# A change to a kernel

A Trainium2 kernel in raw Bass. Each change is traced through the code before it is run; then its result is given, and at the end why.

## The inputs

From the reference program:

~~~python
kernel_name = 'mk_recurrent_d1_jaxref_r4_8e75fa'
~~~

The reference program's inputs, by name, type and shape:

~~~text
L0_attn_x: float32 [8, 1024, 256]
L0_attn_Wq: float32 [256, 256]
L0_attn_Wk: float32 [256, 256]
L0_attn_Wv: float32 [256, 256]
L0_attn_Wo: float32 [256, 256]
L0_attn_rel_emb: float32 [32, 16]
L0_ffn_router_weight: float32 [8, 256]
L0_ffn_gate_up_proj: float32 [8, 512, 256]
L0_ffn_down_proj: float32 [8, 256, 256]
~~~

## The kernel

This version passes the check below. Parts that the changes do not touch are left out, as marked.

~~~python
from contextlib import ExitStack
import concourse.bass as bass
from concourse import mybir
F32 = mybir.dt.float32
BF16 = mybir.dt.bfloat16
I32 = mybir.dt.int32
U32 = mybir.dt.uint32
ALU = mybir.AluOpType
ACT = mybir.ActivationFunctionType
AX = mybir.AxisListType
P = 128
B, S, D = 8, 1024, 256
H, HD = 16, 16
G = 4
NG = H // G
T = S // P
NT = B * T
KD = D // P
E, F = 8, 256
NU = B * NG
EPS = 1e-5
BIG = 1.0e30
LOWEST = -3.0e38
NBUCKET = 32
NREL = 2 * P + P
QCAP = B * S
NX = 2 * B * S // P + E
DUMMY = E * QCAP
NROW = DUMMY + E * P
QTERM = (0, 0, 0, 1, 1, 2)
KTERM = (0, 1, 2, 0, 1, 0)
NTERM = len(QTERM)
KROWS = NTERM * HD
MROWS = 3
def phase_a(nc, x, cst, xs, xT_dram, slots_dram, dl_dram, fvec_dram, frow_dram, tab, unused):
    with ExitStack() as ctx:
        def sb(name, shape, dt=F32):
            return ctx.enter_context(nc.sbuf_tensor("a_" + name, shape, dt))
        def sem(name):
            return ctx.enter_context(nc.semaphore("a_" + name))
        ps = ctx.enter_context(nc.psum_tensor("a_ps", [P, 8, 512], F32))
# ... lines 42 to 117 left out
        CST = 16 * 7
# ... lines 119 to 125 left out
            def load(blk, j):
                sp.dma_start(xb[:, j], x[bass.ds(blk * S, S), :].rearrange("(t p) d -> p t d", p=P)
                             ).then_inc(x_loaded[j], 16)
            def store(blk, j):
                sp.wait_ge(xT_ready, blk * 4 + 4)
                sp.dma_start(xT_dram[bass.ds(blk, 1)].rearrange("o p k s -> (o p) k s"),
                             xT[:, j]).then_inc(xT_stored[j], 16)
                sp.wait_ge(slot_ready, blk + 1)
                sp.dma_start(slots_dram[bass.ds(blk, 1)].rearrange("o p s -> (o p) s"),
                             slot[:, j]).then_inc(slot_stored[j], 16)
                sp.dma_start(dl_dram[bass.ds(blk, 1)].rearrange("o p s -> (o p) s"),
                             dl[:, j]).then_inc(slot_stored[j], 16)
# ... lines 138 to 160 left out
        def _(pool):
            nc.gpsimd.memset(zero[:], 0.0).then_inc(zero_ready, 1)
            nc.gpsimd.iota(pcol[:], [[0, 1]], channel_multiplier=1,
                           allow_small_or_imprecise_dtypes=True).then_inc(iota_ready, 1)
            nc.gpsimd.iota(tnum[:], [[1, NX]], channel_multiplier=0,
                           allow_small_or_imprecise_dtypes=True).then_inc(iota_ready, 1)
            def scatter(blk, j):
                pool.wait_ge(xn_ready, blk * T + T)
                pool.wait_ge(slot_ready, blk + 1)
                pool.sem_inc(ppassed, 1)
                for c in range(2):
                    for t in range(T):
                        nc.gpsimd.indirect_dma_start(
                            xs[:, :], bass.IndirectOffsetOnAxis(ap=slot[:, j, c * T + t:c * T + t + 1], axis=0),
                            xn[:, j, t, :], None).then_inc(scattered[j], 16)
# ... lines 176 to 188 left out
        def _(act):
            def block_(i, j):
                blk = i * 2 + j
                act.wait_ge(var_ready, blk + 1)
                nc.scalar.activation(sd[:], var[:], ACT.Sqrt).then_inc(sd_ready, 1)
                if not isinstance(i, int):
                    act.wait_ge(xT_stored[j], i * 16)
                for c in range(4):
                    act.wait_ge(xnT_psum, blk * 4 + c + 1)
                    nc.scalar.copy(xT[:, j, :, c * 256:(c + 1) * 256],
                                   ps[:, c % 2, :].rearrange("p (k s) -> p k s", k=KD)
                                   ).then_inc(xT_ready, 1)
# ... lines 201 to 206 left out
        def _(v):
            n = [0]
            V = nc.vector
            def seq(ins):
                ins.then_inc(dve, 1)
                n[0] += 1
                v.wait_ge(dve, base[0] + n[0])
                return ins
# ... lines 215 to 222 left out
            def block_(i, j):
# ... lines 224 to 241 left out
                seq(V.tensor_tensor(rstd[:], r0[:], r3[:], ALU.mult))
                if not isinstance(i, int):
                    v.wait_ge(scattered[j], i * (16 * 2 * T))
                    v.wait_ge(xnT_psum, blk * 4 - 4)
# ... lines 246 to 252 left out
                for c, src in ((0, lg), (1, lg2)):
                    if c == 1:
                        seq(V.scalar_tensor_tensor(out=lg2[:], in0=hot[:, 0], scalar=LOWEST,
                                                   in1=lg[:], op0=ALU.mult, op1=ALU.add))
                    seq(V.tensor_reduce(top[:, c, :], src[:], AX.X, ALU.max))
                    seq(V.tensor_tensor(eq[:], src[:], top[:, c, :].unsqueeze(2).to_broadcast([P, T, E]),
                                        ALU.is_equal))
                    seq(V.tensor_tensor(eq[:], eq[:], rev[:], ALU.mult))
                    seq(V.tensor_reduce(code[:], eq[:], AX.X, ALU.max))
                    seq(V.tensor_tensor(hot[:, c], rev[:], code[:].unsqueeze(2).to_broadcast([P, T, E]),
                                        ALU.is_equal))
                seq(V.tensor_tensor(both[:], hot[:, 0], hot[:, 1], ALU.add))
                for t in range(T):
                    ins = V.tensor_tensor(acum[:, t + 1, :], acum[:, t, :], both[:, t, :], ALU.add)
                    if t < T - 1:
                        seq(ins)
                    else:
                        ins.then_inc(acum_ready, 1)
                v.wait_ge(pos_psum, blk + 1)
# ... lines 272 to 275 left out
                seq(V.tensor_copy(acum[:, 0, :], acum[:, T, :]))
                if not isinstance(i, int):
                    v.wait_ge(slot_stored[j], i * 32)
                for c in range(2):
# ... lines 280 to 286 left out
            start = 4
            per = first - start
            with v.Fori(1, B // 2) as i:
                n[0] = 0
                base[0] = i * per + start
                for j in range(2):
                    block_(i, j)
            assert n[0] == per
            n[0] = 0
            base[0] = start + per * (B // 2)
            v.wait_ge(cnt_psum, 1)
            v.wait_ge(iota_ready, 2)
# ... lines 299 to 325 left out
        def _(pe):
            M = nc.tensor
            pe.wait_ge(cst_loaded, CST)
            pe.wait_ge(dve, 4)
            M.matmul(ps[0:H, 4, 0:NREL], rel[:], fone[:, 0, :], start=True, stop=True)
            M.matmul(ps[0:H, 5, 0:NREL], rel[:], fone[:, 1, :], start=True, stop=True).then_inc(f_psum, 1)
            def block_(i, j):
                blk = i * 2 + j
                past = not isinstance(blk, int) or blk >= 1
                for c in range(4):
                    pe.wait_ge(xn_ready, blk * T + 2 * c + 2)
                    if past or c >= 2:
                        pe.wait_ge(xT_ready, blk * 4 + c - 1)
                    for k in range(KD):
# ... lines 340 to 355 left out
                M.matmul(ps[:, 3, 0:T * E], lower[:], both[:].rearrange("p t e -> p (t e)"),
                         start=True, stop=False)
                M.matmul(ps[:, 3, 0:T * E], ones[:], acum[:, 0:T, :].rearrange("p t e -> p (t e)"),
                         start=False, stop=True).then_inc(pos_psum, 1)
            for j in range(2):
                block_(0, j)
# ... lines 362 to 364 left out
            pe.wait_ge(pos_read, B)
            M.matmul(ps[:, 3, 0:E], ones[:], acum[:, T, :], start=True, stop=True).then_inc(cnt_psum, 1)
def phase_b(nc, cst, xs, ys, tab):
    U = 4
    with ExitStack() as ctx:
        def sb(name, shape, dt=F32):
            return ctx.enter_context(nc.sbuf_tensor("b_" + name, shape, dt))
        def sem(name):
            return ctx.enter_context(nc.semaphore("b_" + name))
        ps = ctx.enter_context(nc.psum_tensor("b_ps", [P, 8, 512], F32))
# ... lines 375 to 397 left out
        y_stored = [sem(f"y_stored{n}") for n in range(2)]
        def fixed(t):
            return isinstance(t, int)
        def loop(eng, body):
            for j in range(U):
                body(0, j)
            with eng.Fori(1, NX // U - 1) as i:
                for j in range(U):
                    body(i, j)
            for j in range(U):
                body(NX // U - 1, j)
        block = ctx.enter_context(nc.Block())
        @block.sync
        def _(sp):
            sp.dma_start(ident[:], cst["ident"]).then_inc(w_loaded, 16)
            sp.dma_start(wgu[:], cst["wgu"]).then_inc(w_loaded, 16)
            sp.dma_start(wd[:], cst["wd"]).then_inc(w_loaded, 16)
            def body(i, j):
                t = i * U + j
                if not fixed(t) or t >= U:
                    sp.wait_ge(xT_psum, t - U + 1)
                row = nc.sync.value_load(tab[0:1, 0, bass.ds(t, 1)], min_val=0, max_val=NROW - P)
                sp.dma_start(xt[:, j, :], xs[bass.ds(row, P), :]).then_inc(x_loaded[j], 16)
            loop(sp, body)
        @block.gpsimd
        def _(pool):
            def body(i, j):
                t = i * U + j
                pool.wait_ge(y_ready, t + 1)
                pool.dma_start(ys[bass.ds(t * P, P), :], y[:, j % 2, :]).then_inc(y_stored[j % 2], 16)
            loop(pool, body)
            for n in range(2):
                pool.wait_ge(y_stored[n], 16 * (NX // 2))
        @block.tensor
        def _(pe):
            M = nc.tensor
            pe.wait_ge(w_loaded, 48)
            def transpose_x(i, jj):
                t, j = i * U + jj, jj % U
                pe.wait_ge(x_loaded[j], (i + jj // U) * 16 + 16)
                if not fixed(t) or t >= 2:
                    pe.wait_ge(xT_ready, t - 1)
                for k in range(KD):
                    ins = M.transpose(xt_ps[:, j % 2, k * P:(k + 1) * P], xt[:, j, k * P:(k + 1) * P], ident[:])
                ins.then_inc(xT_psum, 1)
            def gate_up(t, j, e):
                pe.wait_ge(xT_ready, t + 1)
                if not fixed(t) or t >= 2:
                    pe.wait_ge(h_ready, t - 1)
                for k in range(KD):
                    ins = M.matmul(gu_ps[:, j % 2, :], xT[:, j % 2, k, :],
                                   wgu[:, bass.ds(e, 1), k, :].rearrange("p o n -> p (o n)"),
                                   start=(k == 0), stop=(k == KD - 1))
                ins.then_inc(gu_psum, 1)
            def transpose_h(t, j):
                pe.wait_ge(h_ready, t + 1)
                if not fixed(t) or t >= 2:
                    pe.wait_ge(hT_ready, t - 1)
                for k in range(KD):
                    ins = M.transpose(ht_ps[:, j % 2, k * P:(k + 1) * P], h[:, j % 2, k * P:(k + 1) * P], ident[:])
                ins.then_inc(hT_psum, 1)
            def down(t, j, e):
                pe.wait_ge(hT_ready, t + 1)
                if not fixed(t) or t >= 2:
                    pe.wait_ge(y_ready, t - 1)
                for k in range(KD):
                    ins = M.matmul(y_ps[:, j % 2, 0:D], hT[:, j % 2, k, :],
                                   wd[:, bass.ds(e, 1), k, :].rearrange("p o n -> p (o n)"),
                                   start=(k == 0), stop=(k == KD - 1))
                ins.then_inc(y_psum, 1)
            def expert(t):
                return nc.tensor.value_load(tab[0:1, 1, bass.ds(t, 1)], min_val=0, max_val=E - 1)
            def body(i, j):
                t = i * U + j
                if not fixed(t) or t < NX - 1:
                    transpose_x(i, j + 1)
                gate_up(t, j, expert(t))
                if not fixed(t) or t >= 1:
                    transpose_h(t - 1, (j - 1) % U)
                if not fixed(t) or t >= 2:
                    down(t - 2, (j - 2) % U, expert(t - 2))
            transpose_x(0, 0)
# ... lines 480 to 484 left out
        def _(act):
            def copy_x(t, j):
                act.wait_ge(xT_psum, t + 1)
                if not fixed(t) or t >= 2:
                    act.wait_ge(gu_psum, t - 1)
                nc.scalar.copy(xT[:, j % 2].rearrange("p k s -> p (k s)"),
                               xt_ps[:, j % 2, 0:D]).then_inc(xT_ready, 1)
            def tanh(t, j):
                act.wait_ge(gu_psum, t + 1)
                if not fixed(t) or t >= 2:
                    act.wait_ge(ga_ready, t - 1)
                nc.scalar.activation(th[:, j % 2, :], gu_ps[:, j % 2, 0:F], ACT.Tanh,
                                     scale=0.5).then_inc(th_ready, 1)
            def copy_h(t, j):
                act.wait_ge(hT_psum, t + 1)
                if not fixed(t) or t >= 2:
                    act.wait_ge(y_psum, t - 1)
                nc.scalar.copy(hT[:, j % 2].rearrange("p k s -> p (k s)"),
                               ht_ps[:, j % 2, 0:F]).then_inc(hT_ready, 1)
            def body(i, j):
                t = i * U + j
                if not fixed(t) or t < NX - 1:
                    copy_x(t + 1, (j + 1) % U)
                tanh(t, j)
                if not fixed(t) or t >= 1:
                    copy_h(t - 1, (j - 1) % U)
            copy_x(0, 0)
# ... lines 512 to 514 left out
        def _(v):
            V = nc.vector
            def swiglu(t, j):
                v.wait_ge(th_ready, t + 1)
                V.scalar_tensor_tensor(out=ga[:, j % 2, :], in0=th[:, j % 2, :], scalar=1.0,
                                       in1=gu_ps[:, j % 2, 0:F], op0=ALU.add, op1=ALU.mult).then_inc(ga_ready, 1)
                v.wait_ge(ga_ready, t + 1)
                if not fixed(t) or t >= 2:
                    v.wait_ge(hT_psum, t - 1)
                V.tensor_tensor(h[:, j % 2, :], gu_ps[:, j % 2, F:2 * F], ga[:, j % 2, :],
                                ALU.mult).then_inc(h_ready, 1)
            def copy_y(i, jj):
                t, j = i * U + jj, jj % U
                v.wait_ge(y_psum, t + 1)
                if not fixed(t) or t >= 2:
                    v.wait_ge(y_stored[j % 2], (i * (U // 2) + jj // 2) * 16)
                V.tensor_copy(y[:, j % 2, :], y_ps[:, j % 2, 0:D]).then_inc(y_ready, 1)
            def body(i, j):
                t = i * U + j
                swiglu(t, j)
                if not fixed(t) or t >= 2:
                    copy_y(i, j - 2)
            loop(v, body)
            copy_y(NX // U, -2)
            copy_y(NX // U, -1)
def phase_c(nc, cst, xT_dram, frow_dram, part_dram, ctx_dram):
    with ExitStack() as ctx:
        def sb(name, shape, dt=F32):
            return ctx.enter_context(nc.sbuf_tensor("c_" + name, shape, dt))
        def sem(name):
            return ctx.enter_context(nc.semaphore("c_" + name))
        ps = ctx.enter_context(nc.psum_tensor("c_ps", [P, 8, 512], F32))
        NS = 3
        st_ps = [ps[:, n, :] for n in range(NS)]
        o_ps = ps[:, 3:5].rearrange("p b n -> p (b n)")
        NR = 3
        ring = [ps[:, 5 + n, :] for n in range(NR)]
        PS = 2 * G
        ident = sb("ident", [P, P])
# ... lines 554 to 567 left out
        rest = sb("rest", [P, S])
        mp = sb("mp", [P, G * T, 3])
        mx = sb("mx", [P, G * T])
        mpart = [sb(f"mpart{n}", [G * T, P], BF16) for n in range(3)]
        mr = sb("mr", [G * T, P])
        prob = sb("prob", [P, PS, S])
        oT = sb("oT", [P, S])
        rs = sb("rs", [P, T * G])
        cn = sb("cn", [P, 2, T, G * HD])
        w_loaded = sem("w_loaded")
        bias_loaded = sem("bias_loaded")
        kones = sem("kones")
        vones = sem("vones")
        mp_set = sem("mp_set")
        passed = sem("passed")
        x_loaded = sem("x_loaded")
        ring_full = sem("ring_full")
        qkf_ready = sem("qkf_ready")
        v_ready = sem("v_ready")
        rope_step = sem("rope_step")
        qk_ready = sem("qk_ready")
        p0_ready = sem("p0_ready")
        flat_ready = sem("flat_ready")
        rest_ready = sem("rest_ready")
        p1_ready = sem("p1_ready")
        p2_ready = sem("p2_ready")
        part_stored = sem("part_stored")
        stack_loaded = [sem(f"stack_loaded{n}") for n in range(2)]
        max_done = sem("max_done")
        mx_ready = sem("mx_ready")
        mr_ready = sem("mr_ready")
        m_ready = sem("m_ready")
        m_loaded = sem("m_loaded")
        st_full = sem("st_full")
        biased = sem("biased")
        exped = sem("exped")
        pv_done = sem("pv_done")
        oT_ready = sem("oT_ready")
        o_ready = sem("o_ready")
        rs_ready = sem("rs_ready")
        cn_ready = sem("cn_ready")
        cn_stored = [sem(f"cn_stored{n}") for n in range(2)]
        NW = 4
        NSTACK = 6
        def max_items():
            out = []
            for qt in range(T):
                last = (qt + 1) * P
                near = min(last, 512)
                per = 512 // near
                for h0 in range(0, G, per):
                    out.append(("near", qt, h0, per, last - near, near))
                far = last - near
                if far:
                    per = 512 // far if far <= 256 else 1
                    for h0 in range(0, G, per):
                        out.append(("far", qt, h0, per, 0, far))
            return out
        MAXI = max_items()
        NMAX = len(MAXI)
        PROJ = [("proj", p) for p in range(T // 2)]
        QKT = [("qkT", c) for c in range(2)]
        PIECES = [(kt, h, c, min(S - kt * P, c + 512))
                  for kt in range(T) for h in range(G) for c in range(0, S - kt * P, 512)]
        NP = len(PIECES)
        UPTO = [sum(1 for p in PIECES if p[0] <= kt) for kt in range(T)]
        assert NP % NS == 0
        PV = [(kt, max(kt * P, c), c + 512) for kt in range(T) for c in (0, 512) if kt * P < c + 512]
        NPV = len(PV)
        PV_UPTO = [sum(1 for p in PV if p[0] <= kt) for kt in range(T)]
        def cost(it):
            if it[0] == "proj":
                return 1280, 0
            if it[0] == "qkT":
                return 450, 0
            if it[0] == "mT":
                return 100, 500
            kind, qt, h0, per, k0, keys = it
            wn = min(2 * P, keys)
            far = 90 + per * (keys - wn) if keys > wn else 0
            return 216, per * (70 + wn) + far if kind == "near" else 90 + per * keys
        LEAD = 7
        QKT_AT, PROJ_AT = 10, 20
        START = -3
        def plan(u):
            fixed = isinstance(u, int)
            maxi = [] if fixed and not -1 <= u < NU - 1 else list(MAXI)
            qkt = [] if fixed and not -2 <= u < NU - 2 else list(QKT)
            proj = [] if fixed and not -3 <= u < NU - 3 else list(PROJ)
            mT = [("mT",)] if maxi else []
            out = []
            if fixed and u < 0:
                return ([("ring", it) for it in qkt] + [("p1", c) for _, c in qkt]
                        + [("ring", it) for it in maxi[:8] + proj + maxi[8:] + mT])
            spent = [0, 0]
            own = []
            for kt in range(T):
                for h in range(G):
                    own += [("piece", q, p) for q, p in enumerate(PIECES) if p[:2] == (kt, h)]
                    if kt and h in (1, 2):
                        own += [("pv", *p) for p in [p for p in PV if p[0] == kt - 1][h - 1:h]]
            def own_cost(st):
                if st[0] == "pv":
                    return 1.67 * (st[3] - st[2]) + 20, 0
                kt, h, c, e = st[2]
                return 0.42 * (e - c), 0 if c else 70 + min(2 * P, e)
            total = [sum(own_cost(st)[e] for st in own)
                     + sum(cost(it)[e] for it in maxi + qkt + proj + mT) for e in range(2)]
            def spend(c):
                for e in range(2):
                    spent[e] += c[e] / max(total[e], 1)
            def emit(items):
                it = items.pop(0)
                out.append(("ring", it))
                spend(cost(it))
            before = {2: "last", 5: "back", 7: "norm"}
            for n in range(LEAD + 1):
                if n in before and (not fixed or u >= 1):
                    out.append((before[n],))
                if maxi and n < LEAD:
                    emit(maxi)
            second = []
            for n, st in enumerate(own):
                out.append(st)
                spend(own_cost(st))
                if second and n >= second[0]:
                    out += [("p1", 0), ("p1", 1)]
                    second = []
                while True:
                    if qkt and n >= QKT_AT:
                        emit(qkt)
                        second = [n + 4]
                    elif maxi and spent[1] <= spent[0]:
                        emit(maxi)
                        if not maxi:
                            break
                    elif mT and not maxi:
                        emit(mT)
                    elif proj and n >= PROJ_AT and spent[1] > spent[0]:
                        emit(proj)
                    else:
                        break
            for items in (maxi, mT, proj):
                while items:
                    emit(items)
            return out
        plans = {u: plan(u) for u in [*range(START, 1), 1, NU - 3, NU - 2, NU - 1]}
        def plan_of(u):
            return plans[u if isinstance(u, int) and u in plans else 1]
        def ring_of(u):
            return [st[1] for st in plan_of(u) if st[0] == "ring"]
        NI = len(ring_of(1))
        assert NI % NR == 0 and all(len(ring_of(u)) == NI for u in (-1, 0, 1))
        NFILL = sum(len(ring_of(u)) for u in range(START, -1))
        def ring_no(u, r):
            if isinstance(u, int) and u < -1:
                return sum(len(ring_of(w)) for w in range(START, u)) + r
            short = NI - len(ring_of(NU - 3)) if isinstance(u, int) and u == NU - 2 else 0
            return u * NI + (NI + NFILL - short + r)
        def bank_no(u, r):
            return ring_no(u if isinstance(u, int) else 1, r) % NR
        def run(eng, body):
            for u in range(START, NG):
                body(u, u // NG, u % NG)
            with eng.Fori(1, B - 1) as i:
                for j in range(NG):
                    body(i * NG + j, i, j)
            for j in range(NG):
                body(NU - NG + j, B - 1, j)
        def steps(u):
            r = 0
            for st in plan_of(u):
                if st[0] == "ring":
                    st = (*st, r)
                    r += 1
                yield st
        def later(u, n):
            return not isinstance(u, int) or u >= n
        block = ctx.enter_context(nc.Block())
        @block.sync
        def _(sp):
            def load_x(b):
                if later(b, 1):
                    sp.wait_ge(v_ready, b * NG * (T // 2))
                sp.dma_start(xT[:], xT_dram[bass.ds(b, 1)].rearrange("o p k s -> (o p) k s")
                             ).then_inc(x_loaded, 16)
            def load_stacks(u, j):
                for n, ready in enumerate((p0_ready, p1_ready, p2_ready)):
                    sp.wait_ge(ready, u * 2 + 2)
                    sp.dma_start(part_dram[n], part[n][:]).then_inc(part_stored, 16)
                sp.wait_ge(part_stored, u * 48 + 48)
                half = G * HD * S
                for stack, terms, at in ((qst, QTERM, 0), (kst, KTERM, half)):
                    t = 0
                    while t < NTERM:
                        step = terms[t + 1] - terms[t] if t + 1 < NTERM else 0
                        n = 1
                        while step >= 0 and t + n < NTERM and terms[t + n] - terms[t + n - 1] == step:
                            n += 1
                        src = bass.AP(tensor=part_dram.tensor, offset=terms[t] * 2 * half + at,
                                      ap=[[step * 2 * half, n], [G * S, HD], [1, G * S]])
                        sp.dma_start(stack[t * HD:(t + n) * HD, j % NG].rearrange("p h s -> p (h s)"),
                                     src).then_inc(stack_loaded[j % 2], 16)
                        t += n
            def load_m(u, j):
                sp.wait_ge(m_ready, u * 3 + 3)
                for n in range(3):
                    sp.dma_start(qst[KROWS + n:KROWS + n + 1, j % NG, :, :].rearrange("o h (q i) -> o (h q) i", i=P),
                                 mpart[n][:]).then_inc(m_loaded, 16)
            def store(u, j, b):
                sp.wait_ge(cn_ready, u + 1)
                sp.dma_start(ctx_dram[bass.ds(b * S, S), j * G * HD:(j + 1) * G * HD]
                             .rearrange("(t p) d -> p t d", p=P), cn[:, j % 2]).then_inc(cn_stored[j % 2], 16)
            load_x(0)
            for dst, name in ((wqkv, "wqkv"), (ident, "ident"), (cos, "cos"), (sin, "sin")):
                sp.dma_start(dst[:], cst[name]).then_inc(w_loaded, 16)
            def body(u, i, j):
                items = ring_of(u)
                if later(u, 1):
                    store(u - 1, (j - 1) % NG, i if j else i - 1)
                if QKT[0] in items:
                    if later(u, -1):
                        sp.wait_ge(stack_loaded[(j + 1) % 2], (i * 2 + (j + 1) // 2 + 1) * 16 * NSTACK)
                    load_stacks(u + 2, (j + 2) % NG)
                if MAXI[0] in items:
                    load_m(u + 1, (j + 1) % NG)
                if j == 0 and not (isinstance(i, int) and i == B - 1):
                    load_x(i + 1)
            run(sp, body)
            store(NU - 1, NG - 1, B - 1)
            for n in range(2):
                sp.wait_ge(cn_stored[n], 16 * (NU // 2))
        @block.tensor
        def _(pe):
            M = nc.tensor
            def take(u, r):
                k = 0
                if r >= NR:
                    it = ring_of(u)[r - NR]
                elif isinstance(u, int) and u == START:
                    return
                else:
                    prev = ring_of(u - 1) if isinstance(u, int) else ring_of(1)
                    it, k = prev[len(prev) - NR + r], -1
                if it[0] == "proj":
                    pe.wait_ge(v_ready, (u + (3 + k)) * (T // 2) + (it[1] + 1))
                elif it[0] == "qkT":
                    pe.wait_ge(flat_ready, (u + (2 + k)) * 2 + (it[1] + 1))
                elif it[0] == "mT":
                    pe.wait_ge(mr_ready, (u + (1 + k)) + 1)
                else:
                    pe.wait_ge(max_done, (u + (1 + k)) * NMAX + (MAXI.index(it) + 1))
            def proj(i, j, p, bank):
                if p == 0 and j % NG == 0:
                    pe.wait_ge(x_loaded, (i + j // NG) * 16 + 16)
                for t in range(2):
                    for k in range(KD):
                        ins = M.matmul(bank[:, t * 256:t * 256 + 3 * G * HD],
                                       xT[:, k, (2 * p + t) * P:(2 * p + t + 1) * P],
                                       wqkv[:, k, j % NG, :], start=(k == 0), stop=(k == KD - 1))
                ins.then_inc(ring_full, 1)
            def qkT(u, c, bank):
                pe.wait_ge(qk_ready, u * 2 + c + 1)
                for t in range(4):
                    ins = M.transpose(bank[:, t * P:(t + 1) * P], qk[:, 4 * c + t, :], ident[:])
                ins.then_inc(ring_full, 1)
            def maxi(u, i, j, it, bank):
                if it == MAXI[0]:
                    pe.wait_ge(stack_loaded[j % 2], (i * 2 + (j // 2 + 1)) * (16 * NSTACK))
                kind, qt, h0, per, k0, keys = it
                for h in range(h0, h0 + per):
                    c = (h - h0) * keys
                    ins = M.matmul(bank[:, c:c + keys], qst[0:KROWS, j % NG, h, qt * P:(qt + 1) * P],
                                   kst[0:KROWS, j % NG, h, k0:k0 + keys], start=True, stop=True)
                ins.then_inc(ring_full, 1)
            def mT(u, bank):
                pe.wait_ge(mx_ready, u + 1)
                M.transpose(bank[0:G * T, 0:P], mx[:], ident[:]).then_inc(ring_full, 1)
            def piece(u, j, q, kt, h, c, e):
                if q == 0:
                    pe.wait_ge(m_loaded, u * 48 + 48)
                if later(u, 1) or q >= NS:
                    pe.wait_ge(exped, u * NP + q - NS + 1)
                M.matmul(st_ps[q % NS][:, 0:e - c], kst[0:KROWS + MROWS, j, h, kt * P:(kt + 1) * P],
                         qst[0:KROWS + MROWS, j, h, kt * P + c:kt * P + e],
                         start=True, stop=True).then_inc(st_full, 1)
            def pv(u, g, kt, c0, c1):
                pe.wait_ge(exped, u * NP + UPTO[kt])
                if kt == 0 and c0 == 0 and later(u, 1):
                    pe.wait_ge(cn_ready, u)
                for h in range(G):
                    ins = M.matmul(o_ps[32 * h:32 * h + 32, c0:c1], vst[:, g, kt, h, :],
                                   prob[:, (kt * G + h) % PS, c0 - kt * P:c1 - kt * P],
                                   start=(kt == 0), stop=(kt == (3 if c1 == 512 else T - 1)))
                ins.then_inc(pv_done, 1)
            def back(u):
                pe.wait_ge(oT_ready, u + 1)
                for t in range(T):
                    ins = M.transpose(o_ps[:, t * P:(t + 1) * P], oT[:, t * P:(t + 1) * P], ident[:])
                ins.then_inc(o_ready, 1)
            def body(u, i, j):
                for st in steps(u):
                    if st[0] == "piece":
                        piece(u, j, st[1], *st[2])
                    elif st[0] == "pv":
                        pv(u, j, *st[1:])
                    elif st[0] == "last":
                        pv(u - 1, (j - 1) % NG, *PV[-1])
                    elif st[0] == "back":
                        back(u - 1)
                    elif st[0] == "ring":
                        it, r = st[1:]
                        bank = ring[bank_no(u, r)]
                        take(u, r)
                        if it[0] == "proj":
                            proj(i, j + 3, it[1], bank)
                        elif it[0] == "qkT":
                            qkT(u + 2, it[1], bank)
                        elif it[0] == "mT":
                            mT(u + 1, bank)
                        else:
                            maxi(u + 1, i, j + 1, it, bank)
            pe.wait_ge(w_loaded, 16 * NW)
            pe.wait_ge(kones, 1)
            pe.wait_ge(vones, 2)
            run(pe, body)
            pv(NU - 1, NG - 1, *PV[-1])
            back(NU - 1)
        @block.vector
        def _(v):
            V = nc.vector
# ... lines 899 to 901 left out
            v.wait_ge(bias_loaded, 16 * 2 * H)
            def maxi(u, j, it, bank):
                kind, qt, h0, per, k0, keys = it
                bank = bank[:, 0:per * keys].rearrange("p (h k) -> p h k", h=per)
                out = mp[:].rearrange("p (h q) n -> p h q n", h=G)[:, h0:h0 + per, qt, :]
                if kind == "near":
                    wn = min(2 * P, keys)
                    if keys > wn:
                        V.tensor_reduce(out[:, :, 1], bank[:, :, 0:keys - wn], AX.X, ALU.max)
                    else:
                        v.sem_inc(passed, 1)
                    for h in range(per):
                        ins = V.tensor_tensor_reduce(
                            out=bank[:, h, keys - wn:keys], in0=bank[:, h, keys - wn:keys],
                            in1=biasT[:, (j % NG) * G + h0 + h, 2 * P - wn:2 * P],
                            scale=1.0, scalar=LOWEST, op0=ALU.add, op1=ALU.max,
                            accum_out=out[:, h, 0:1])
                else:
                    ins = V.tensor_reduce(out[:, :, 2], bank, AX.X, ALU.max)
                ins.then_inc(max_done, 1)
                if it == MAXI[-1]:
                    v.wait_ge(max_done, u * NMAX + NMAX)
                    V.tensor_reduce(mx[:], mp[:], AX.X, ALU.max).then_inc(mx_ready, 1)
            def mT(u, bank):
                if later(u, 1):
                    v.wait_ge(m_loaded, u * 48)
                src = bank[0:G * T, 0:P]
                V.tensor_scalar(mpart[0][:], src, -1.0, None, ALU.mult).then_inc(m_ready, 1)
                v.wait_ge(m_ready, u * 3 + 1)
                V.scalar_tensor_tensor(out=mr[:], in0=src, scalar=-1.0, in1=mpart[0][:], op0=ALU.mult,
                                       op1=ALU.subtract).then_inc(mr_ready, 1)
                v.wait_ge(mr_ready, u + 1)
                V.tensor_copy(mpart[1][:], mr[:]).then_inc(m_ready, 1)
                v.wait_ge(m_ready, u * 3 + 2)
                V.tensor_tensor(mpart[2][:], mr[:], mpart[1][:], ALU.subtract).then_inc(m_ready, 1)
            def add_bias(u, j, q, kt, h):
                v.wait_ge(st_full, u * NP + q + 1)
                w = min(2 * P, S - kt * P)
                V.tensor_tensor(st_ps[q % NS][:, 0:w], st_ps[q % NS][:, 0:w],
                                bias[:, j * G + h, 0:w], ALU.add).then_inc(biased, 1)
            def norm(u, i, jj):
                j = jj % NG
                v.wait_ge(o_ready, u + 1)
                heads = o_ps.rearrange("p (h z) -> p h z", z=2 * HD)
                V.reciprocal(rs[:], heads[:, :, HD]).then_inc(rs_ready, 1)
                v.wait_ge(rs_ready, u + 1)
                if later(u, 2):
                    v.wait_ge(cn_stored[j % 2], (i * 2 + jj // 2) * 16)
                V.tensor_tensor(cn[:, j % 2].rearrange("p t (h z) -> p (t h) z", z=HD), heads[:, :, 0:HD],
                                rs[:].unsqueeze(2).to_broadcast([P, T * G, HD]), ALU.mult).then_inc(cn_ready, 1)
            def body(u, i, j):
                for st in steps(u):
                    if st[0] == "piece" and st[2][2] == 0:
                        add_bias(u, j, st[1], *st[2][:2])
                    elif st[0] == "norm":
                        norm(u - 1, i, j - 1)
                    elif st[0] == "ring" and st[1][0] not in ("proj", "qkT"):
                        it, r = st[1:]
                        v.wait_ge(ring_full, ring_no(u, r) + 1)
                        if it[0] == "mT":
                            mT(u + 1, ring[bank_no(u, r)])
                        else:
                            maxi(u + 1, j + 1, it, ring[bank_no(u, r)])
            run(v, body)
            norm(NU - 1, B - 1, NG - 1)
        @block.scalar
        def _(act):
# ... lines 969 to 974 left out
            act.wait_ge(vones, 2)
            def proj(u, j, p, bank):
                src = bank.rearrange("p (t c) -> p t c", t=2)
                w = 2 * G * HD
                at = slice(2 * p, 2 * p + 2)
                nc.scalar.copy(qkf[:, at, :], src[:, :, 0:w]).then_inc(qkf_ready, 1)
                nc.scalar.copy(vst[:, j % NG, at, :, 0:HD],
                               src[:, :, w:w + G * HD].rearrange("p t (h z) -> p t h z", z=HD)).then_inc(v_ready, 1)
            def qkT(u, c, bank):
                at = slice(c * 512, (c + 1) * 512)
                if later(u, 1) and c == 0:
                    act.wait_ge(part_stored, u * 48)
                nc.scalar.copy(part[0][:, at], bank).then_inc(p0_ready, 1)
                nc.scalar.copy(rest[:, at], bank).then_inc(flat_ready, 1)
            def second(u, c):
                act.wait_ge(rest_ready, u * 2 + c + 1)
                nc.scalar.copy(part[1][:, c * 512:(c + 1) * 512],
                               rest[:, c * 512:(c + 1) * 512]).then_inc(p1_ready, 1)
            def piece(u, q, kt, h, c, e):
                if h == 0 and c == 0 and (later(u, 1) or kt >= 2):
                    act.wait_ge(pv_done, u * NPV + (PV_UPTO[kt - 2] if kt >= 2 else kt - 1))
                if c == 0:
                    act.wait_ge(biased, u * (T * G) + (kt * G + h + 1))
                else:
                    act.wait_ge(st_full, u * NP + q + 1)
                nc.scalar.activation(prob[:, (kt * G + h) % PS, c:e], st_ps[q % NS][:, 0:e - c],
                                     ACT.Exp).then_inc(exped, 1)
            def copy_o(u):
                act.wait_ge(pv_done, u * NPV + NPV)
                nc.scalar.copy(oT[:], o_ps).then_inc(oT_ready, 1)
            def body(u, i, j):
                for st in steps(u):
                    if st[0] == "piece":
                        piece(u, st[1], *st[2])
                    elif st[0] == "last":
                        copy_o(u - 1)
                    elif st[0] == "p1":
                        second(u + 2, st[1])
                    elif st[0] == "ring" and st[1][0] in ("proj", "qkT"):
                        it, r = st[1:]
                        act.wait_ge(ring_full, ring_no(u, r) + 1)
                        if it[0] == "proj":
                            proj(u + 3, j + 3, it[1], ring[bank_no(u, r)])
                        else:
                            qkT(u + 2, it[1], ring[bank_no(u, r)])
            run(act, body)
            copy_o(NU - 1)
        @block.gpsimd
        def _(pool):
# ... lines 1024 to 1027 left out
            def unit(u):
                wh = G * HD // 2
                def halves(a):
                    return a.rearrange("p t (a z) -> p t a z", a=2)
                for c in range(2):
                    at = slice(4 * c, 4 * c + 4)
                    pool.wait_ge(qkf_ready, u * 4 + (2 * c + 2))
                    if later(u, 1) or c:
                        pool.wait_ge(qk_ready, u * 2 + c)
                    nc.gpsimd.tensor_tensor(ra[:], qkf[:, at, :], cos[:, at, :], ALU.mult).then_inc(rope_step, 1)
                    for o in range(2):
                        to, of = slice(o * wh, (o + 1) * wh), slice((1 - o) * wh, (2 - o) * wh)
                        nc.gpsimd.tensor_tensor(halves(rb[:])[:, :, :, to], halves(qkf[:, at, :])[:, :, :, of],
                                                halves(sin[:, at, :])[:, :, :, to], ALU.mult).then_inc(rope_step, 1)
                    pool.wait_ge(rope_step, u * 6 + (3 * c + 3))
                    nc.gpsimd.tensor_tensor(qk[:, at, :], ra[:], rb[:], ALU.add).then_inc(qk_ready, 1)
                for c in range(2):
                    at = slice(c * 512, (c + 1) * 512)
                    pool.wait_ge(flat_ready, u * 2 + (c + 1))
                    nc.gpsimd.tensor_tensor(rest[:, at], rest[:, at], part[0][:, at],
                                            ALU.subtract).then_inc(rest_ready, 1)
                for c in range(2):
                    at = slice(c * 512, (c + 1) * 512)
                    pool.wait_ge(p1_ready, u * 2 + (c + 1))
                    nc.gpsimd.tensor_tensor(part[2][:, at], rest[:, at], part[1][:, at],
                                            ALU.subtract).then_inc(p2_ready, 1)
            unit(0)
            with pool.Fori(1, NU) as u:
                unit(u)
def phase_d(nc, x, cst, ctx_dram, ys, slots_dram, dl_dram, unused, out):
    with ExitStack() as ctx:
        def sb(name, shape, dt=F32):
            return ctx.enter_context(nc.sbuf_tensor("d_" + name, shape, dt))
        def sem(name):
            return ctx.enter_context(nc.semaphore("d_" + name))
        ps = ctx.enter_context(nc.psum_tensor("d_ps", [P, 8, 512], F32))
# ... lines 1064 to 1104 left out
        def old(b, n):
            return not isinstance(b, int) or b >= n
        @block.sync
        def _(sp):
# ... lines 1109 to 1130 left out
        def _(pool):
            pool.wait_ge(yi_ready, 1)
            for b in range(B):
                if b >= 2:
                    pool.wait_ge(fb_ready, (b - 1) * T)
                for t in range(T):
                    for c, y in ((0, y1), (1, y2)):
                        nc.gpsimd.indirect_dma_start(
                            y[:, b % 2, t, :], None, ys[:, :],
                            bass.IndirectOffsetOnAxis(ap=yi[:, b, c * T + t:c * T + t + 1], axis=0)
                        ).then_inc(y_loaded[b % 2], 16)
        @block.tensor
        def _(pe):
            M = nc.tensor
            pe.wait_ge(cst_loaded, 64)
            def tile(i, b, t):
                pass
# ... lines 1148 to 1164 left out
        def _(act):
            act.wait_ge(cst_loaded, 64)
            nc.scalar.activation(ex[:], dl[:], ACT.Exp).then_inc(w_step, 1)
            for i in range(NT):
                act.wait_ge(cT_psum, i + 1)
                if i >= 2:
                    act.wait_ge(s_psum, i - 1)
                nc.scalar.copy(cT[:, i % 2, :], ps[:, i % 2, 0:D]).then_inc(cT_ready, 1)
                act.wait_ge(fb_ready, i + 1)
                if i >= 2:
                    act.wait_ge(fc_ready, i - 1)
                nc.scalar.activation(th[:, i % 2, :], fb[:, i % 2, :], ACT.Tanh, scale=0.5).then_inc(th_ready, 1)
        @block.vector
        def _(v):
            V = nc.vector
# ... lines 1180 to 1182 left out
            for e in range(1, E):
                V.tensor_scalar(yg[:], slot[:], float(e * QCAP), None, ALU.is_ge).then_inc(y_step, 1)
                v.wait_ge(y_step, 2 * e)
                V.scalar_tensor_tensor(out=yf[:], in0=yg[:], scalar=unused[:, e - 1:e], in1=yf[:],
                                       op0=ALU.mult, op1=ALU.subtract, reverse1=True).then_inc(y_step, 1)
                v.wait_ge(y_step, 2 * e + 1)
            V.tensor_copy(yi[:], yf[:]).then_inc(yi_ready, 1)
# ... lines 1190 to 1198 left out
            def mix(i):
                b, t = i // T, i % T
                if t == 0:
                    v.wait_ge(y_loaded[b % 2], 32 * T * (b // 2 + 1))
                    v.wait_ge(x_loaded[b % 2], 16 * (b // 2 + 1))
                V.tensor_scalar(fa[:, i % 2, :], y1[:, b % 2, t, :], w1[:, b, t:t + 1], None,
                                ALU.mult).then_inc(fa_ready, 1)
                v.wait_ge(fa_ready, i + 1)
                V.scalar_tensor_tensor(out=fb[:, i % 2, :], in0=y2[:, b % 2, t, :], scalar=w2[:, b, t:t + 1],
                                       in1=fa[:, i % 2, :], op0=ALU.mult, op1=ALU.add).then_inc(fb_ready, 1)
            def gate(i):
# ... lines 1210 to 1217 left out
                v.wait_ge(fd_ready, i + 1)
                if t == 0 and b >= 2:
                    v.wait_ge(o_stored[b % 2], 16 * (b // 2))
                V.scalar_tensor_tensor(out=ob[:, b % 2, t, :], in0=fd[:, i % 2, :], scalar=0.5,
# ... lines 1222 to 1227 left out
def build(nc, x, cst, out):
    xs = nc.dram_tensor("queue_x", [NROW, D], F32, kind="Internal").ap()
    ys = nc.dram_tensor("tiles_y", [NX * P, D], F32, kind="Internal").ap()
    xT_dram = nc.dram_tensor("xT", [B, P, KD, S], F32, kind="Internal").ap()
    slots_dram = nc.dram_tensor("slots", [B, P, 2 * T], U32, kind="Internal").ap()
    dl_dram = nc.dram_tensor("logit_diff", [B, P, T], F32, kind="Internal").ap()
    fvec_dram = nc.dram_tensor("bias_by_distance", [H, 2, NREL], F32, kind="Internal").ap()
    frow_dram = nc.dram_tensor("bias_rows", [H, P, 2, NREL], F32, kind="Internal").ap()
    part_dram = nc.dram_tensor("parts", [3, P, S], BF16, kind="Internal").ap()
    ctx_dram = nc.dram_tensor("context", [B * S, D], F32, kind="Internal").ap()
    with nc.sbuf_tensor("tile_table", [1, 2, NX], I32) as tab, nc.sbuf_tensor("unused", [P, E], F32) as unused:
# ... lines 1239 to 1242 left out
def shape_constants():
# ... lines 1244 to 1252 left out
    def rope_table(t):
        q = np.repeat(t * scale, G, axis=1)
        k = np.repeat(t, G, axis=1)
        return np.ascontiguousarray(np.concatenate([q, k], 1).reshape(T, P, 2 * G * HD).transpose(1, 0, 2)).astype(f32)
# ... lines 1257 to 1266 left out
    fone[NBUCKET, ~seen] = -BIG
    back = 2 * P - 1 - np.arange(NREL) + (P - 1)
    fone = np.stack([fone, fone[:, np.maximum(back, 0)]], 1)
    e = np.arange(E, dtype=f32)
    return {
# ... lines 1272 to 1279 left out
def kernel(L0_attn_x, L0_attn_Wq, L0_attn_Wk, L0_attn_Wv, L0_attn_Wo, L0_attn_rel_emb,
# ... lines 1281 to 1284 left out
    def rows(w):
        return np.ascontiguousarray(np.asarray(w).reshape(KD, P, -1).transpose(1, 0, 2))
# ... lines 1287 to 1303 left out
    aps = {n: nc.dram_tensor("in_" + n, a.shape, mybir.dt.from_np(a.dtype), kind="ExternalInput").ap()
           for n, a in data.items()}
    out = nc.dram_tensor("out", [B * S, D], F32, kind="ExternalOutput").ap()
    build(nc, aps["x"], aps, out)
    res = run_bass_kernel_spmd(nc, [{"in_" + n: a for n, a in data.items()}], core_ids=[0])
    return res.results[0]["out"].reshape(B, S, D)
~~~

## The check

Each version is built for the chip and then run in the instruction-level simulator with its race detector on. The run must end, and the outputs must be finite and agree with the reference within bounds. A version can fail by a data race, a semaphore race, a deadlock, NaN or inf, wrong values, a read of memory that it has not written, or a refusal by the build. The simulator fills memory that was never written with NaN and refuses most reads of bytes that still belong to an earlier tile.

## Change 1, to the kernel above

~~~diff
--- before.py
+++ after.py
@@ -635,82 +635,46 @@
         PV = [(kt, max(kt * P, c), c + 512) for kt in range(T) for c in (0, 512) if kt * P < c + 512]
         NPV = len(PV)
         PV_UPTO = [sum(1 for p in PV if p[0] <= kt) for kt in range(T)]
-        def cost(it):
-            if it[0] == "proj":
-                return 1280, 0
-            if it[0] == "qkT":
-                return 450, 0
-            if it[0] == "mT":
-                return 100, 500
-            kind, qt, h0, per, k0, keys = it
-            wn = min(2 * P, keys)
-            far = 90 + per * (keys - wn) if keys > wn else 0
-            return 216, per * (70 + wn) + far if kind == "near" else 90 + per * keys
-        LEAD = 7
-        QKT_AT, PROJ_AT = 10, 20
+        OWN = []
+        for kt in range(T):
+            for h in range(G):
+                OWN += [("piece", q, p) for q, p in enumerate(PIECES) if p[:2] == (kt, h)]
+                if kt and h in (1, 2):
+                    OWN += [("pv", *p) for p in [p for p in PV if p[0] == kt - 1][h - 1:h]]
+        MAX_AT = (0, 0, 0, 0, 0, 2, 3, 3, 5, 7, 9, 10, 12, 13, 14, 15, 19, 19, 21, 23, 24, 24, 27, 29,
+                  31, 32, 32, 34, 37, 38, 39, 39, 44, 44, 46, 48, 50, 51)
+        QKT_AT = (9, 13)
+        PROJ_AT = (19, 29, 44, 50)
+        MT_AT = 55
+        P1_AT = 18
+        END_AT = (2, 5, 6)
         START = -3
+        assert len(MAX_AT) == NMAX
         def plan(u):
             fixed = isinstance(u, int)
-            maxi = [] if fixed and not -1 <= u < NU - 1 else list(MAXI)
-            qkt = [] if fixed and not -2 <= u < NU - 2 else list(QKT)
-            proj = [] if fixed and not -3 <= u < NU - 3 else list(PROJ)
-            mT = [("mT",)] if maxi else []
+            todo = []
+            if not fixed or -1 <= u < NU - 1:
+                todo += [*zip(MAX_AT, MAXI), (MT_AT, ("mT",))]
+            if not fixed or -2 <= u < NU - 2:
+                todo += [*zip(QKT_AT, QKT)]
+            if not fixed or u < NU - 3:
+                todo += [*zip(PROJ_AT, PROJ)]
+            if fixed and u < 0:
+                late = [("ring", it) for _, it in todo if it not in QKT + PROJ]
+                early = [("ring", it) for _, it in todo if it in QKT + PROJ]
+                split = [("p1", c) for c in range(2)] if u > START else []
+                return early + split + late
             out = []
-            if fixed and u < 0:
-                return ([("ring", it) for it in qkt] + [("p1", c) for _, c in qkt]
-                        + [("ring", it) for it in maxi[:8] + proj + maxi[8:] + mT])
-            spent = [0, 0]
-            own = []
-            for kt in range(T):
-                for h in range(G):
-                    own += [("piece", q, p) for q, p in enumerate(PIECES) if p[:2] == (kt, h)]
-                    if kt and h in (1, 2):
-                        own += [("pv", *p) for p in [p for p in PV if p[0] == kt - 1][h - 1:h]]
-            def own_cost(st):
-                if st[0] == "pv":
-                    return 1.67 * (st[3] - st[2]) + 20, 0
-                kt, h, c, e = st[2]
-                return 0.42 * (e - c), 0 if c else 70 + min(2 * P, e)
-            total = [sum(own_cost(st)[e] for st in own)
-                     + sum(cost(it)[e] for it in maxi + qkt + proj + mT) for e in range(2)]
-            def spend(c):
-                for e in range(2):
-                    spent[e] += c[e] / max(total[e], 1)
-            def emit(items):
-                it = items.pop(0)
-                out.append(("ring", it))
-                spend(cost(it))
-            before = {2: "last", 5: "back", 7: "norm"}
-            for n in range(LEAD + 1):
-                if n in before and (not fixed or u >= 1):
-                    out.append((before[n],))
-                if maxi and n < LEAD:
-                    emit(maxi)
-            second = []
-            for n, st in enumerate(own):
-                out.append(st)
-                spend(own_cost(st))
-                if second and n >= second[0]:
+            for n in range(len(OWN) + 1):
+                here = [("ring", it) for at, it in todo if at == n]
+                if n == 0 and (not fixed or u >= 1):
+                    for at, step in reversed([*zip(END_AT, ("last", "back", "norm"))]):
+                        here.insert(at, (step,))
+                out += here
+                if n == P1_AT and any(it in QKT for _, it in todo):
                     out += [("p1", 0), ("p1", 1)]
-                    second = []
-                while True:
-                    if qkt and n >= QKT_AT:
-                        emit(qkt)
-                        second = [n + 4]
-                    elif maxi and spent[1] <= spent[0]:
-                        emit(maxi)
-                        if not maxi:
-                            break
-                    elif mT and not maxi:
-                        emit(mT)
-                    elif proj and n >= PROJ_AT and spent[1] > spent[0]:
-                        emit(proj)
-                    else:
-                        break
-            for items in (maxi, mT, proj):
-                while items:
-                    emit(items)
-            return out
+                out += [("step", *st) for st in OWN[n:n + 1]]
+            return [st[1:] if st[0] == "step" else st for st in out]
         plans = {u: plan(u) for u in [*range(START, 1), 1, NU - 3, NU - 2, NU - 1]}
         def plan_of(u):
             return plans[u if isinstance(u, int) and u in plans else 1]
~~~

### Trace

1. The diff, in order.
- Hunk part a: `cost`, `LEAD` and the scalar `QKT_AT, PROJ_AT` go. In come `OWN` (pieces and `pv` steps) and the tables `MAX_AT`, `QKT_AT`, `PROJ_AT`, `MT_AT`, `P1_AT`, `END_AT`, with `assert len(MAX_AT) == NMAX`.
- Part b: `plan(u)` builds `todo` from the tables. The negative-unit order becomes early, split, late.
- Part c: for `u >= 0`, items due at `n` precede `OWN[n]`. `last`, `back` and `norm` are inserted into the list at `n == 0`, and `p1` goes at 18.
- No buffer, operand or semaphore declaration changes. What changes is the order in which phase C engines touch `ring` banks 5 to 7, `st_ps`, `o_ps`, `qkf`, `rest`, `part`, and the semaphores waited on there.

2. Do the build asserts hold? `max_items`: near items for qt 0 to 7 are 1, 2, 4, 4, 4, 4, 4, 4 = 27. Far items for qt 4 to 7 are 1, 2, 4, 4 = 11. `NMAX` is 38. `MAX_AT` has 24 entries on its first line and 14 on the second, 38. A full unit has 38 + 1 + 2 + 4 = 45 ring items, and 45 % 3 = 0. Units -1, 0 and 1 all have 45, so `all(len(ring_of(u)) == NI ...)` holds.

3. Is every table entry reached? `PIECES`: kt 0 to 3 give two per head, kt 4 to 7 give one, so 4 × 12 = 48. `PV` has 12 entries, and `OWN` takes those of kt-1 = 0 to 6, which is 4 × 2 + 3 = 11. `len(OWN)` is 59, and `range(len(OWN) + 1)` covers 0 to 59. The largest position is `MT_AT = 55`, so nothing is dropped. The twelfth PV is the `last` step.

4. Are ring numbers still right at the ends? Unit -3 has 4 `proj`; unit -2 has 2 `qkT` and 4 `proj`; `NFILL` = 10. `ring_no(-1, 0)` = -45 + 45 + 10 = 10, as it should be. Unit 29 lacks `proj`: 41 items, so `short` = 4 for unit 30, and `ring_no(30, 0)` = 1350 + 55 - 4 = 1401, which equals 29·45 + 55 + 41 = 1401. Unit 31 has no ring items. `take` in unit -2, r = 0 reads index 1 of the previous list, `("proj", 1)`, and waits `v_ready` ≥ (-2 + 2)·4 + 2 = 2, the right projection.

5. Does the fill order starve or overwrite? In unit -2 the order is qkT 0, qkT 1, four `proj`, then p1. ACT's `proj` writes `qkf` for unit 1 while Pool may still read it for unit 0. ACT first passes `act.wait_ge(ring_full, ring_no(u, r) + 1)` for qkT 1, and PE had passed `pe.wait_ge(qk_ready, u * 2 + c + 1)` for it. The Pool multiplies on `qkf` precede `qk_ready` through the `rope_step` wait, so the overwrite is ordered. In unit -1, `maxi(0)` needs the stacks for unit 0, whose p1 ran in unit -2; no cycle.

6. Does the steady p1 position fit? qkT is at 9 and 13 and p1 at 18, then `proj` from 19. `second` waits `rest_ready`, which follows both `flat_ready` increments and Pool's subtraction. The stacks loaded for u + 2 precede SP's `load_m(u + 1)`, and no consumer needs either before the next unit. `part[0]` reuse is closed by `act.wait_ge(part_stored, u * 48)`.

7. Where do `last`, `back`, `norm` land in a middle unit? `reversed([...])` yields norm at 6, back at 5, last at 2. At `n == 0`, `here` is five max items m0 to m4. `insert(6, norm)` appends it: m0..m4, norm. `insert(5, back)`: m0..m4, back, norm. `insert(2, last)`: m0, m1, last, m2, m3, m4, back, norm. The order last, back, norm is right, and each engine takes its share in that order.

8. What if there are no max items? For u = 31 = `NU - 1`, `-1 <= u < NU - 1` is false, `u < NU - 2` is false, `u < NU - 3` is false. `todo` is empty, `here` is `[]`, and `u >= 1` holds. Python `insert` beyond the end appends: `insert(6, norm)` gives [norm]; `insert(5, back)` gives [norm, back]; `insert(2, last)` gives [norm, back, last]. The order is reversed. Unit 30 still has its 38 max items, so only unit 31 is hit. It is used: `run` ends with `body(NU - NG + j, B - 1, j)`, j = 3, and `plans` holds key `NU - 1`.

9. What do the engines do in unit 31?
- PE skips `norm`, then `back(30)`: `pe.wait_ge(oT_ready, u + 1)`, that is 31. Its next step would be `last`, `pv(30, 2, *PV[-1])`.
- `oT_ready` is incremented only by ACT's `copy_o`, once per unit. Units 0 to 29 supply 30. The 31st is `copy_o(30)`, in ACT's unit 31 at `last`.
- `copy_o(30)` waits `pv_done` ≥ 30·12 + 12 = 372. By then `pv_done` is 30·12 for units 0 to 29 plus 11 of unit 30 from `OWN` = 371.
- The 372nd is `ins.then_inc(pv_done, 1)` in the `last` step, behind PE's blocked wait on the same queue.
- DVE waits `o_ready` ≥ 31 in `norm(30)`, which only the blocked `back(30)` can give.

Is there another incrementer that frees PE? `pv_done` appears only in `pv`, `oT_ready` only in `copy_o`, and PE runs its stream in program order, so the wait blocks the later matmul. The cycle PE → ACT → PE is closed on every schedule.

10. Could anything earlier fail? Unit 0 has `u >= 1` false, so no end steps. In units 1 to 30 the PE, DVE and ACT streams come from one common plan; ring waits look three items back, and `piece` waits `exped` three pieces back, both already issued in every stream. `pv` at kt = 0 waits `cn_ready`, raised by `norm` earlier in the same plan. No earlier stall or uncovered reuse appears.

11. Forecast: the asserts hold and the first 31 units should run as planned. In unit 31 the reversed end steps leave PE waiting for `oT_ready` 31, ACT for `pv_done` 372 and DVE for `o_ready` 31. This is certain and schedule-independent, so the run should hang in phase C.

Verdict before the run: it deadlocks (chance of passing: 2 in 100).

### Result

The version deadlocked.

~~~text
DeadlockException: Deadlock detected!
simulate(): machine quiescent with 39 timeline(s) still parked — deadlock:
  core 0 I-10184: parked on SemWait { wait: SyncWait { sync_type: semaphore, id: 179, ant_name: Some("c_o_ready"), wait_mode: sem_ge_imm, wait_value: Some(31), wait_reg: None }, receive_overhead_ns: 7 }
  core 0 I-12309: parked on SemWait { wait: SyncWait { sync_type: semaphore, id: 177, ant_name: Some("c_pv_done"), wait_mode: sem_ge_imm, wait_value: Some(372), wait_reg: None }, receive_overhead_ns: 8 }
  core 0 I-12504: parked on SemWait { wait: SyncWait { sync_type: semaphore, id: 96, ant_name: Some("barrier_Pool_Activation_PE_DVE_SP_gather"), wait_mode: sem_ge_imm, wait_value: Some(4), wait_reg: None }, receive_overhead_ns: 8 }
  core 0 I-3048: parked on SemWait { wait: SyncWait { sync_type: semaphore, id: 181, ant_name: Some("c_cn_ready"), wait_mode: sem_ge_imm, wait_value: Some(31), wait_reg: None }, receive_overhead_ns: 0 }
  core 0 I-7161: parked on SemWait { wait: SyncWait { sync_type: semaphore, id: 178, ant_name: Some("c_oT_ready"), wait_mode: sem_ge_imm, wait_value: Some(31), wait_reg: None }, receive_overhead_ns: 29 }
[cut]
~~~

## Trying a fix

Steps 8 and 9 found it: unit 31's empty `here` reverses the inserts, parking PE on `c_oT_ready` 31, ACT on `c_pv_done` 372 and DVE on `c_o_ready` 31; SP's `c_cn_ready` 31 follows. The repair must cap each position at the ring-item count before any insert.

~~~diff
--- before.py
+++ after.py
@@ -669,6 +669,7 @@
                 here = [("ring", it) for at, it in todo if at == n]
                 if n == 0 and (not fixed or u >= 1):
+                    room = len(here)
                     for at, step in reversed([*zip(END_AT, ("last", "back", "norm"))]):
-                        here.insert(at, (step,))
+                        here.insert(min(at, room), (step,))
                 out += here
                 if n == P1_AT and any(it in QKT for _, it in todo):
~~~

With `room` 0 all three inserts go to the front, giving last, back, norm in unit 31, so PE issues the 372nd `pv_done` before it waits for `oT_ready` 31. With `room` 5 the order of step 7 is unchanged, and ring numbers and counts stay as they were. The remaining risk is a race or stall that the deadlock hid in unit 31 or in phase D, whose printed code the change leaves alone; that risk is small. Chance of passing: 94 in 100.

The patched version passed the check.

The run confirms that, with the positions capped, unit 31 runs through and no second fault appears; the patched version was not run on a chip. The patch cures the fault: it gives up no overlap and no table, and no other printed place needs mending. The cause's "must cap each position" is too strong: inserting in forward order at 2, 6 and 7 would give the same lists.

## Why change 1 failed

The rule that decides the case is Python's: `insert` with an index past the end appends. Inserting from the highest position down keeps the order only while the list is long enough for the lower positions. The original plan appended each step in rising `n`, with no dependence on list length. A chip would likely hang too (not run): the Trainium skill's page on debugging hangs lists unsatisfiable semaphore waits as a cause.

The trace in hindsight. The forecast was right. Step 8 decided it, and step 9's count matches the message. One wording in step 9 is false: "`pv_done` appears only in `pv`"; its increment stands only there, but `piece` and `copy_o` wait on it, and `back` waits on `oT_ready`. The conclusion about incrementers stands. Step 6 is too broad where it says that `rest_ready` follows both `flat_ready` increments: Pool's first subtraction waits for the first of them alone, and the verdict does not turn on it. Recounts of 38, 45, 59, 10, 1401 and 360 + 11 agree. The patched version keeps the tables, so its run bears out the conclusions of steps 5, 6 and 10, for the simulator alone. No step named a second fault, and the run showed none.

To carry over. When a schedule list is built by inserting steps at fixed positions, run it for the unit whose list is empty or short: Python's `insert` past the end appends, and reversed insertion can then reverse the steps.
